# A change to a kernel

A Trainium2 kernel in raw Bass for eight cores. Each change is traced through the code before it is run; then its result is given, and at the end why.

## The inputs

From the reference program:

~~~python
kernel_name = 'mk_seq_preln_d1_jaxref_2048_bbc73f'
def setup_inputs(seed: int = 0):
    np.random.seed(seed)
    _w = jnp.asarray
    def _L0_attn_setup():
        import jax, jax.numpy as jnp
        import numpy as np
        B, T, D_IN, D_OUT = (2, 2048, 2048, 2048)
        N_HEADS, N_KV_HEADS = (32, 8)
        HEAD_DIM = D_OUT // N_HEADS
        N_REP = N_HEADS // N_KV_HEADS
        ROPE_BASE = 10000.0
        def _rope_freqs(head_dim, length, base=ROPE_BASE):
            theta = 1.0 / base ** (jnp.arange(0, head_dim, 2, dtype=jnp.float32) / head_dim)
            pos = jnp.arange(length, dtype=jnp.float32)
            freqs = jnp.outer(pos, theta)
            return (jnp.cos(freqs), jnp.sin(freqs))
        def _apply_rope(x, cos, sin):
            half = x.shape[-1] // 2
            x1, x2 = (x[..., :half], x[..., half:])
            c = cos[None, None, :, :]
            s = sin[None, None, :, :]
            return jnp.concatenate([x1 * c - x2 * s, x2 * c + x1 * s], axis=-1)
        key = jax.random.key(seed)
        ks = jax.random.split(key, 5)
        scale = 1.0 / np.sqrt(D_IN)
        return {'x': jax.random.normal(ks[0], (B, T, D_IN), dtype=jnp.float32), 'Wq': jax.random.normal(ks[1], (D_IN, D_OUT), dtype=jnp.float32) * scale, 'Wk': jax.random.normal(ks[2], (D_IN, N_KV_HEADS * HEAD_DIM), dtype=jnp.float32) * scale, 'Wv': jax.random.normal(ks[3], (D_IN, N_KV_HEADS * HEAD_DIM), dtype=jnp.float32) * scale, 'Wo': jax.random.normal(ks[4], (D_OUT, D_OUT), dtype=jnp.float32) * scale}
    _L0_attn_in = _L0_attn_setup()
    def _L0_ffn_setup():
        import jax, jax.numpy as jnp
        import numpy as np
        SEQ, BS, D, F, E = (1024, 2, 2048, 2048, 8)
        key = jax.random.key(seed)
        ks = jax.random.split(key, 8)
        s = 0.02
        return {'hidden_states': jax.random.normal(ks[0], (SEQ, BS, D), jnp.float32), 'router_w': jax.random.normal(ks[1], (D, E), jnp.float32) * s, 'gate_w': jax.random.normal(ks[2], (E, D, F), jnp.float32) * s, 'up_w': jax.random.normal(ks[3], (E, D, F), jnp.float32) * s, 'down_w': jax.random.normal(ks[4], (E, F, D), jnp.float32) * s, 'shared_gate_w': jax.random.normal(ks[5], (D, F), jnp.float32) * s, 'shared_up_w': jax.random.normal(ks[6], (D, F), jnp.float32) * s, 'shared_down_w': jax.random.normal(ks[7], (F, D), jnp.float32) * s}
    _L0_ffn_in = _L0_ffn_setup()
    _d = {
        "L0_attn_x": _L0_attn_in["x"],
        "L0_attn_Wq": _L0_attn_in["Wq"],
        "L0_attn_Wk": _L0_attn_in["Wk"],
        "L0_attn_Wv": _L0_attn_in["Wv"],
        "L0_attn_Wo": _L0_attn_in["Wo"],
        "L0_ffn_router_w": _L0_ffn_in["router_w"],
        "L0_ffn_gate_w": _L0_ffn_in["gate_w"],
        "L0_ffn_up_w": _L0_ffn_in["up_w"],
        "L0_ffn_down_w": _L0_ffn_in["down_w"],
        "L0_ffn_shared_gate_w": _L0_ffn_in["shared_gate_w"],
        "L0_ffn_shared_up_w": _L0_ffn_in["shared_up_w"],
        "L0_ffn_shared_down_w": _L0_ffn_in["shared_down_w"],
    }
    _x0 = _d["L0_attn_x"]
    _d["L0_attn_x"] = jax.random.normal(jax.random.fold_in(jax.random.key(seed), 1), (2, 4096, 2048), dtype=_x0.dtype)
    del _x0
    return _d
~~~

## The kernel

This version passes the check below. Parts that the changes do not touch are left out, as marked.

~~~python
import contextlib
import numpy as np
import ml_dtypes
import concourse.bass as bass
import concourse.mybir as mybir
from concourse.bass_utils import run_bass_kernel_spmd
F32 = mybir.dt.float32
BF16 = mybir.dt.bfloat16
AF = mybir.ActivationFunctionType
ALU = mybir.AluOpType
AX = mybir.AxisListType
BFNP = ml_dtypes.bfloat16
I32 = mybir.dt.int32
U8 = mybir.dt.uint8
D = 2048
T = 4096
NT = 1024
NDC = 16
NBLK = 8
BT = 512
NPAIR = 16
LAG = 3
NP = 6
KB = 1024
NE = 8
NSB = 15
NSL = NSB * 128
NC1 = 16
NC2 = 8
XLATE = 3
NU = 4
class Mem:
    def __init__(self, nc):
        def din(name, shape, dtype):
            return nc.dram_tensor(name, shape, dtype, kind="ExternalInput").ap()
        self.d_xbt = din("xbt", [D, T], F32)
        self.d_xot = din("xot", [D, NT], F32)
        self.d_wq = din("wq_l", [16, 128, 16, 128], F32)
        self.d_wk = din("wk_l", [128, 16, 512], F32)
        self.d_wv = din("wv_l", [128, 16, 512], F32)
        self.d_wo = din("wo_l", [4, 128, 16, 512], F32)
        self.d_rw = din("rw_l", [128, 128], F32)
        self.d_xtok = din("xtok", [NT, D], F32)
        self.d_wgu = din("wgu_l", [NE, NC1, 128, 4096], F32)
        self.d_wdn = din("wdn_l", [NE, NC2, 128, 4096], F32)
        self.d_sgu = din("sgu_l", [NC1, 128, 4096], F32)
        self.d_sdn = din("sdn_l", [NC2, 128, 4096], F32)
        self.d_id = din("identf", [128, 128], F32)
        self.d_idb = din("identb", [128, 128], BF16)
        self.d_ltri = din("ltri", [128, 128], BF16)
        self.d_tok = din("tokid", [128, 16], I32)
        self.d_rt = din("rotT", [128, 128], BF16)
        self.d_ck = din("crepk", [128, T], BF16)
        self.d_sk = din("srepk", [128, T], BF16)
        self.d_cq = din("crepq", [128, NT], BF16)
        self.d_sq = din("srepq", [128, NT], BF16)
        self.d_msk = din("cmask", [128, 64], BF16)
        self.d_cn = din("consts", [128, 40], F32)
        self.d_y = nc.dram_tensor("y", [NT, D], F32, kind="ExternalOutput").ap()
        def dram(name, shape, dtype):
            return nc.dram_tensor(name, shape, dtype, kind="Internal").ap()
        self.d_xln = dram("xln_dram", [NT, D], BF16)
        self.d_x1 = dram("x1_dram", [128, NC2 * 8 * 256], F32)
        self.d_res = dram("res_dram", [128, NC2 * 8 * 256], F32)
        self.d_slot = dram("slot_dram", [NSL, 2], I32)
        self.d_yc = [dram(f"yc_dram{c}", [NSL, 256], F32) for c in range(NC2)]
        base = (nc.sbuf_base + 31) // 32 * 32
        R0 = base
        R2 = R0 + 32 * KB
        R1 = R2 + 32 * KB
        R3 = R1 + 33 * KB
        R5 = R3 + 32 * KB
        RES = R5 + 13 * KB
        assert RES + 64 * KB <= nc.sbuf_base + nc.sbuf_bytes_remaining
        def at(name, shape, dtype, off):
            return nc.alloc_sbuf_tensor_at(name, shape, dtype, offset=off).ap()
        self.k_sb = at("k_sb", [128, 4 * T], BF16, R0)
        self.v_sb = at("v_sb", [128, 32 * 768], BF16, RES)
        self.xown = [at(f"xown{i}", [128, NDC * 512], BF16, R2 + 16 * KB * i) for i in range(2)]
        self.ctx_sb = at("ctx_sb", [128, NDC * NT], BF16, R3)
        cur = [R5]
        def r5(name, shape, dtype):
            off = (cur[0] + 31) // 32 * 32
            cur[0] = off + shape[1] * (2 if dtype == BF16 else 4)
            assert cur[0] <= R5 + 13 * KB
            return at(name, shape, dtype, off)
        self.consts = r5("consts_sb", [128, 40], F32)
        self.ident = r5("ident_sb", [128, 128], F32)
# ... lines 89 to 128 left out
        self.wo_sb = [at("wo_sb0", [128, NDC * 512], BF16, R2),
                      at("wo_sb1", [128, NDC * 512], BF16, R2 + 16 * KB),
                      at("wo_sb2", [128, NDC * 512], BF16, R0 + 16 * KB),
                      at("wo_sb3", [128, NDC * 512], BF16, RES + 48 * KB)]
        self.xt = [at(f"xt{i}", [128, D], F32, RES + 8 * KB * i) for i in range(3)]
        self.xln = [at(f"xln{i}", [128, D], BF16, W8 + 4 * KB * i) for i in range(2)]
        self.xlnT = at("xlnT", [128, NDC * NT], BF16, R1)
        SM = RES + 24 * KB
        self.bst = at("bst", [128, 24], F32, SM)
        self.mv = at("mv", [128, 2], F32, SM + 128)
        self.sd2 = at("sd2", [128, 1], F32, SM + 160)
        self.nmr = at("nmr", [128, 1], F32, SM + 192)
        self.w8 = at("w8", [128, 8], F32, SM + 224)
        self.mx8 = at("mx8", [128, 1], F32, SM + 256)
        self.cnt = at("cnt", [128, 64], F32, SM + 320)
        self.off = at("off", [128, 72], F32, SM + 640)
        self.nb = at("nb", [128, 8], F32, SM + 960)
        self.bs = at("bs", [128, 8], F32, SM + 1024)
        self.rk = at("rk", [128, 64], F32, SM + 1088)
        self.sl8 = at("sl8", [128, 8], F32, SM + 1408)
        self.ebf = at("ebf", [128, 16], F32, SM + 1472)
        self.places = at("places", [128, 64 * KB], U8, R0)
        self.ring = [self.places[:, 8 * KB * p:8 * KB * (p + 1)].bitcast(BF16) for p in range(8)]
        self.hsT = at("hsT", [128, NC1 * NT], BF16, R3)
        self.s1 = [at("s1_0", [128, 512], BF16, R1 + 32 * KB), r5("s1_1", [128, 512], BF16)]
        self.stg = [at(f"stg{i}", [128, 1024], F32, R1 + 4 * KB * i) for i in range(NU)]
        self.xsT = at("xsT", [128, NDC * NSL], BF16, RES)
        self.xrow = at("xrow", [128, D], BF16, RES + 60 * KB)
        self.hT = at("hT", [128, NC1 * NSL], BF16, R1)
        self.sl = [at(f"sl{i}", [128, 128], F32, W8 + 512 * i) for i in range(4)]
        self.h = [at(f"h{i}", [128, 128], BF16, W8 + 2 * KB + 256 * i) for i in range(4)]
        self.yst = [at(f"yst{i}", [128, 5 * 256], F32, RES + 5 * KB * i) for i in range(3)]
        self.yg = [at(f"yg{i}", [128, 8 * 256], F32, RES + 16 * KB + 8 * KB * i) for i in range(2)]
        self.rs = [at(f"rs{i}", [128, 8 * 256], F32, RES + 32 * KB + 8 * KB * i) for i in range(2)]
        with contextlib.ExitStack() as st:
            def ps(name, shape):
                return st.enter_context(nc.psum_tensor(name, shape, F32)).ap()
            self.ps_k = [ps(f"ps_k{i}", [128, 512]) for i in range(2)]
# ... lines 167 to 170 left out
        with contextlib.ExitStack() as st:
            def ps(name, shape):
                return st.enter_context(nc.psum_tensor(name, shape, F32)).ap()
# ... lines 174 to 176 left out
            self.ps_q = [ps(f"ps_q{i}", [128, 512]) for i in range(2)]
        with contextlib.ExitStack() as st:
            def ps(name, shape, dtype=F32):
                return st.enter_context(nc.psum_tensor(name, shape, dtype)).ap()
            self.ps_w = [ps(f"ps_w{i}", [128, 512]) for i in range(4)]
            self.ps_t = [ps(f"ps_t{i}", [128, 1024], BF16) for i in range(2)]
            self.ps_l = [ps(f"ps_l{i}", [128, 512]) for i in range(2)]
class Sems:
    NAMES = (
        "cn id rt msk ck wk wv x0 x1 x2 init dch "
        "sm sq ssq xc var sd rc kp ka kr kt kd vp ve "
        "wq0 wq1 qp qa qr q34 sc ex mk av cev cs "
        "k2 zero zs wo0 wo1 wo2 wo3 xi0 xi1 xi2 wm xa st rt2 rs2 xl tt xt0 xt1 "
        "x1s0 x1s1 x1s2 xls0 xls1 lg lgr oh rkp scr slt slf eb rwl rwc sca slr xr "
        "si hh da ul0 ul1 ul2 ul3 us0 us1 us2 us3 "
        "rg0 rg1 rg2 rg3 rg4 rg5 rg6 rg7 bk es ev tt2 dmm hv ye ys0 ys1 ys2 "
        "ga0 ga1 rl0 rl1 fa yo0 yo1"
    ).split()
    def __init__(self, nc):
        self.at = {n: nc.alloc_semaphore("s_" + n) for n in self.NAMES}
    def __getitem__(self, name):
        return self.at[name]
def gp_program(e, m, S):
    for n in range(NBLK + 2):
        if n == 1:
            e.dma_start(out=m.wk_sb.rearrange("p (c m) -> p c m", c=NDC), in_=m.d_wk).then_inc(S["wk"], 16)
            e.dma_start(out=m.wv_sb.rearrange("p (c m) -> p c m", c=NDC), in_=m.d_wv).then_inc(S["wv"], 16)
        if n >= 3:
            e.wait_ge(S["vp"], 4 * (n - 2))
        src = m.d_xbt[:, n * BT:(n + 1) * BT] if n < NBLK else m.d_xot[:, (n - NBLK) * BT:(n - NBLK + 1) * BT]
        e.dma_start(out=m.xring[(n + 1) % 3].rearrange("p (c t) -> p c t", c=NDC),
                    in_=src.rearrange("(c p) t -> p c t", p=128)).then_inc(S[f"x{(n + 1) % 3}"], 16)
    e.dma_start(out=m.rw_sb, in_=m.d_rw).then_inc(S["rwl"], 16)
    e.wait_ge(S["vp"], 4 * NBLK)
    for pair in range(NPAIR):
        if pair >= 2:
            e.wait_ge(S["qp"], 2 * (pair - 1))
        e.dma_start(out=m.wqslab[pair % 2].rearrange("p (c m) -> p c m", c=NDC),
                    in_=m.d_wq[pair]).then_inc(S[f"wq{pair % 2}"], 16)
        if pair == 11:
            e.wait_ge(S["sc"], 48 * 8)
            load_wo(e, m, S, 2)
    e.wait_ge(S["qp"], 2 * NPAIR - 1)
    load_wo(e, m, S, 0)
    e.wait_ge(S["qp"], 2 * NPAIR)
    load_wo(e, m, S, 1)
    e.wait_ge(S["cs"], 2 * NPAIR)
    load_wo(e, m, S, 3)
    def shared(k):
        src = m.d_sgu[k] if k < NC1 else m.d_sdn[k - NC1]
        e.dma_start(out=m.ring[k % 8], in_=src).then_inc(S[f"rg{k % 8}"], 16)
    e.wait_ge(S["sc"], 48 * NPAIR)
    shared(0)
    shared(1)
    e.wait_ge(S["wm"], 32)
    for k in range(2, 8):
        shared(k)
    e.wait_ge(S["slt"], 1)
    e.wait_ge(S["scr"], 1)
    e.wait_ge(S["zs"], 16)
    for i in range(8):
        e.indirect_dma_start(m.d_slot, bass.IndirectOffsetOnAxis(ap=m.idx[:, i:i + 1], axis=0),
                             m.pair_sb[:, 2 * i:2 * i + 2], None).then_inc(S["sca"], 16)
    e.wait_ge(S["slr"], 16)
    e.wait_ge(S["xls0"], 64)
    e.wait_ge(S["xls1"], 64)
    for j in range(3):
        e.wait_ge(S[f"x1s{j}"], (48, 48, 32)[j])
    def rows(b):
        if b >= 1:
            e.wait_ge(S["tt"], 16 + 2 * b)
        e.indirect_dma_start(m.xrow, None, m.d_xln,
                             bass.IndirectOffsetOnAxis(ap=m.slot_sb[:, 2 * b:2 * b + 1], axis=0)
                             ).then_inc(S["xr"], 16)
    rows(0)
    for k in range(NC1):
        e.wait_ge(S["rwc"], 2 * (k + 1))
        shared(8 + k)
        if 1 <= k - XLATE + 1 < NSB:
            rows(k - XLATE + 1)
    for b in range(NC1 - XLATE + 1, NSB):
        rows(b)
    for cc in range(NC1 + NC2):
        for ex in range(NE):
            if cc == 0:
                e.wait_ge(S["dmm"], 8 * (ex + 1))
            else:
                e.wait_ge(S["bk"], NSB * (cc - 1) + ex + 8)
            src = m.d_wgu[ex, cc] if cc < NC1 else m.d_wdn[ex, cc - NC1]
            e.dma_start(out=m.ring[ex], in_=src).then_inc(S[f"rg{ex}"], 16)
        if cc > NC1:
            gather_rows(e, m, S, cc - NC1 - 1)
    gather_rows(e, m, S, NC2 - 1)
def load_wo(e, m, S, dc):
    e.dma_start(out=m.wo_sb[dc].rearrange("p (c n) -> p c n", c=NDC), in_=m.d_wo[dc]).then_inc(S[f"wo{dc}"], 16)
def gather_rows(e, m, S, c):
    for j in range(3):
        e.wait_ge(S[f"ys{j}"], 16 * (c + 1))
    if c >= 2:
        e.wait_ge(S[f"yo{c % 2}"], 16 * (c // 2))
    else:
        e.wait_ge(S["bk"], NSB * NC1)
    for i in range(8):
        e.indirect_dma_start(m.yg[c % 2][:, i * 256:(i + 1) * 256], None, m.d_yc[c],
                             bass.IndirectOffsetOnAxis(ap=m.idx[:, i:i + 1], axis=0)
                             ).then_inc(S[f"ga{c % 2}"], 16)
def sp_program(e, m, S):
# ... lines 284 to 290 left out
    for n in range(NBLK + 2):
        if n >= 1:
            e.wait_ge(S["rc"], n)
        if n < NBLK:
            cs, sn = m.d_ck[:, n * BT:(n + 1) * BT], m.d_sk[:, n * BT:(n + 1) * BT]
        else:
            cs, sn = m.d_cq[:, (n - NBLK) * BT:(n - NBLK + 1) * BT], m.d_sq[:, (n - NBLK) * BT:(n - NBLK + 1) * BT]
        e.dma_start(out=m.ck_sb, in_=cs).then_inc(S["ck"], 16)
        e.dma_start(out=m.sk_sb, in_=sn).then_inc(S["ck"], 16)
    e.wait_ge(S["zero"], 1)
    e.dma_start(out=m.d_slot.rearrange("(b p) k -> p b k", p=128),
                in_=m.slot_sb.rearrange("p (b k) -> p b k", k=2)).then_inc(S["zs"], 16)
    e.wait_ge(S["av"], 48 * NPAIR)
    x1v = m.d_x1.rearrange("p (q i f) -> p q i f", q=NC2, i=8)
    def tile_in(i):
        e.dma_start(out=m.xt[i % 3], in_=m.d_xtok[i * 128:(i + 1) * 128, :]).then_inc(S[f"xi{i % 3}"], 16)
    for i in range(3):
        tile_in(i)
    for i in range(8):
        e.wait_ge(S["xa"], 4 * (i + 1))
        e.dma_start(out=x1v[:, :, i, :], in_=m.xt[i % 3].rearrange("p (q f) -> p q f", q=NC2)
                    ).then_inc(S[f"x1s{i % 3}"], 16)
        e.wait_ge(S["xl"], i + 1)
# ... lines 314 to 323 left out
    def half_in(u):
        e.dma_start(out=m.stg[u % NU], in_=m.d_x1[:, u * 1024:(u + 1) * 1024]).then_inc(S[f"ul{u % NU}"], 16)
# ... lines 326 to 333 left out
    for j in range(NU):
        e.wait_ge(S[f"us{j}"], 64)
    e.wait_ge(S["bk"], NSB * NC1)
    yv = m.d_y.rearrange("(i p) d -> p i d", p=128)
    def result(c):
        e.wait_ge(S["fa"], c + 1)
        e.dma_start(out=yv[:, :, c * 256:(c + 1) * 256], in_=m.yg[c % 2].rearrange("p (i f) -> p i f", i=8)
                    ).then_inc(S[f"yo{c % 2}"], 16)
    for c in range(NC2):
# ... lines 343 to 345 left out
        for j in range(3):
            e.wait_ge(S["ye"], NSB * c + 5 * (j + 1))
            e.dma_start(out=m.d_yc[c].rearrange("(b p) f -> p b f", p=128)[:, 5 * j:5 * j + 5, :],
                        in_=m.yst[j].rearrange("p (b f) -> p b f", b=5)).then_inc(S[f"ys{j}"], 16)
# ... lines 350 to 354 left out
def pe_program(e, m, S):
    def mm(out, lhsT, rhs, start, stop):
        return e.matmul(out, lhsT, rhs, start=start, stop=stop, skip_group_check=True)
    def sums(n):
        xb = m.xring[(n + 1) % 3]
        e.wait_ge(S[f"x{(n + 1) % 3}"], 16 * (n // 3 + 1))
        if n >= 1:
            e.wait_ge(S["xc"], n)
        for c in range(NDC):
            i = mm(m.ps_sum, m.ones_w, xb[:, c * BT:(c + 1) * BT], c == 0, c == NDC - 1)
        i.then_inc(S["sm"], 1)
    def squares(n):
        e.wait_ge(S["sq"], n + 1)
        if n >= 1:
            e.wait_ge(S["var"], n)
        for c in range(NDC):
            i = mm(m.ps_ssq, m.ones_w, m.xsq[:, c * BT:(c + 1) * BT], c == 0, c == NDC - 1)
        i.then_inc(S["ssq"], 1)
    def rotate(k):
        e.wait_ge(S["ka"], k + 1)
        if k >= 2:
            e.wait_ge(S["kt"], k - 1)
        mm(m.ps_r[k % 2], m.rt_sb, m.ka_t[k % 2], True, True).then_inc(S["kr"], 1)
    e.wait_ge(S["init"], 1)
    e.wait_ge(S["rt"], 16)
# ... lines 380 to 411 left out
    def q_part(pair, th, c):
        if c == 0:
            if th == 0:
                e.wait_ge(S[f"wq{pair % 2}"], 16 * (pair // 2 + 1))
            if pair >= 1:
                e.wait_ge(S["q34"], 2 * (pair - 1) + th + 1)
        i = mm(m.ps_q[th], m.wqslab[pair % 2][:, c * 128:(c + 1) * 128],
               m.xown[th][:, c * 512:(c + 1) * 512], c == 0, c == NDC - 1)
        if c == NDC - 1:
            i.then_inc(S["qp"], 1)
    def q_rotate(pair, th):
        e.wait_ge(S["qa"], 2 * pair + th + 1)
        mm(m.ps_q[th], m.rt_sb, m.qa, True, True).then_inc(S["qr"], 1)
    e.wait_ge(S["kd"], 4 * NBLK)
    e.wait_ge(S["ve"], 4 * NBLK)
# ... lines 427 to 432 left out
    for pair in range(NPAIR):
        kch = (3 - pair // 4) * T
        qs = m.qslot[pair % 2]
        for qb in range(2):
# ... lines 437 to 440 left out
            for g in range(nk + LAG):
                if g < nk:
                    lo = max(0, 32 * g - 512 * qb)
                    sc = m.ps_sc[n_sc % 2]
                    if n_sc >= 2:
                        e.wait_ge(S["ex"], n_sc - 1)
                    mm(sc[:, lo:512], m.k_sb[0:64, kch + g * 128: kch + (g + 1) * 128],
                       qs[0:64, qb * 512 + lo:(qb + 1) * 512], True, True)
                    mm(sc[:, 512 + lo:1024], m.k_sb[64:128, kch + g * 128: kch + (g + 1) * 128],
                       qs[64:128, qb * 512 + lo:(qb + 1) * 512], True, True).then_inc(S["sc"], 1)
                    n_sc += 1
                a = g - LAG
                if a >= 0:
                    lo = max(0, 32 * a - 512 * qb)
                    P = m.pslot[(first + a) % NP]
# ... lines 456 to 458 left out
                    else:
                        e.wait_ge(S["ex"], first + a + 1)
                    if a == 0 and blk >= 1:
                        e.wait_ge(S["cev"], blk)
# ... lines 463 to 466 left out
                if pair + 1 < NPAIR:
# ... lines 468 to 471 left out
                    if qb == 1 and g == 20:
                        q_rotate(pair + 1, 1)
    def turn(k, src, group):
        if k >= 2:
            e.wait_ge(S[f"xt{k % 2}"], k // 2)
        for j in range(8):
            c = 8 * group + j
            t = e.transpose(m.ps_t[k % 2][:, j * 128:(j + 1) * 128], src[:, c * 128:(c + 1) * 128], m.identb)
        t.then_inc(S["tt"], 1)
    def turn_tile(i):
        e.wait_ge(S["xl"], i + 1)
        turn(2 * i, m.xln[i % 2], 0)
        turn(2 * i + 1, m.xln[i % 2], 1)
    def route_tile(i):
        for j in range(2):
            e.wait_ge(S[f"xt{j}"], i + 1)
        if i >= 2:
            e.wait_ge(S["lgr"], i - 1)
        for c in range(NDC):
            t = mm(m.ps_l[i % 2][:, 0:8], m.xlnT[:, c * NT + i * 128: c * NT + (i + 1) * 128],
                   m.rw_sb[:, c * 8:(c + 1) * 8], c == 0, c == NDC - 1)
        t.then_inc(S["lg"], 1)
    e.wait_ge(S["cs"], 2 * NPAIR)
    e.wait_ge(S["k2"], 48)
    for i in range(8):
        for dc in range(4):
# ... lines 498 to 501 left out
            for c in range(NPAIR):
                t = mm(m.ps_w[dc], m.ctx_sb[:, c * NT + i * 128: c * NT + (i + 1) * 128],
                       m.wo_sb[dc][:, c * 512:(c + 1) * 512], c == 0, c == NPAIR - 1)
            t.then_inc(S["wm"], 1)
        if i >= 1:
            turn_tile(i - 1)
# ... lines 508 to 514 left out
    e.wait_ge(S["oh"], 8)
    mm(m.ps_l[0][:, 0:64], m.ltri, m.ohot, True, True)
    mm(m.ps_l[1][:, 0:64], m.ones_w, m.ohot, True, True).then_inc(S["rkp"], 1)
    def turn_rows(b):
        e.wait_ge(S["xr"], 16 * (b + 1))
        turn(16 + 2 * b, m.xrow, 0)
        turn(17 + 2 * b, m.xrow, 1)
    for k in range(NC1):
        e.wait_ge(S[f"rg{k % 8}"], 16 * (k // 8 + 1))
        w = m.ring[k % 8]
        for th in range(2):
            n = 2 * k + th
            if n >= 2:
                e.wait_ge(S["si"], n - 1)
            else:
                e.wait_ge(S["xa"], 32)
            for c in range(NDC):
                t = mm(m.ps_w[th], w[:, c * 256:c * 256 + 128],
                       m.xlnT[:, c * NT + th * 512: c * NT + (th + 1) * 512], c == 0, c == NDC - 1)
            if n >= 2:
                e.wait_ge(S["hh"], n - 1)
            for c in range(NDC):
                t = mm(m.ps_w[2 + th], w[:, c * 256 + 128:c * 256 + 256],
                       m.xlnT[:, c * NT + th * 512: c * NT + (th + 1) * 512], c == 0, c == NDC - 1)
            t.then_inc(S["rwc"], 1)
        if k >= XLATE:
            turn_rows(k - XLATE)
    e.wait_ge(S["hh"], 2 * NC1)
    for q in range(NC2):
        k = NC1 + q
        e.wait_ge(S[f"rg{k % 8}"], 16 * (k // 8 + 1))
        w = m.ring[k % 8]
        for i in range(8):
            n = 8 * q + i
            if n >= 4:
                e.wait_ge(S["da"], n - 3)
            for f in range(NC1):
                t = mm(m.ps_w[n % 4][:, 0:256], m.hsT[:, f * NT + i * 128: f * NT + (i + 1) * 128],
                       w[:, f * 256:(f + 1) * 256], f == 0, f == NC1 - 1)
            t.then_inc(S["dmm"], 1)
        if NC1 + q - XLATE < NSB:
            turn_rows(NC1 + q - XLATE)
    e.wait_ge(S["eb"], 1)
    place = []
    for b in range(NSB):
        r = e.alloc_register(f"place{b}")
        e.reg_load(r, m.eblk[0:1, b:b + 1])
        place.append(r)
    def block(n, b, rows):
        with e.register(f"at{n}") as r:
            e.reg_mov(r, place[b])
            v = e.snap(r, donate=True, min_val=0, max_val=7 * 16)
            start = e.lower_val(v * 512)
            for c in range(16):
                step = v * 512 + c * 512
                w = m.places[:, bass.ds(step, 512)].bitcast(BF16)
                t = mm(m.ps_w[n % 4][:, 0:256], rows[:, c * NSL + b * 128: c * NSL + (b + 1) * 128], w,
                       c == 0, c == 15)
                e.free_register(bass.RegisterHandle(name=t.ins.ins[0].regref, engine=mybir.EngineType.PE))
                if c > 0:
                    e.free_register(e.lower_val(step))
            e.free_register(start)
        t.then_inc(S["bk"], 1)
    def turn_h(n):
        c, b = n // NSB, n % NSB
        g = 4 * c + b // 4
        if b % 4 == 0:
            if g >= 2:
                e.wait_ge(S["hv"], g - 1)
        e.wait_ge(S["ev"], n + 1)
        t = e.transpose(m.ps_t[g % 2][:, (b % 4) * 128:(b % 4 + 1) * 128], m.h[n % 4], m.identb)
        t.then_inc(S["tt2"], 1)
    e.wait_ge(S["xt0"], 8 + NSB)
    e.wait_ge(S["xt1"], 8 + NSB)
    e.wait_ge(S["da"], 64)
    for cc in range(NC1 + NC2):
        if cc == NC1:
            turn_h(NSB * NC1 - 2)
            turn_h(NSB * NC1 - 1)
            e.wait_ge(S["hv"], 4 * NC1)
        for b in range(NSB):
            n = NSB * cc + b
            if b < NE:
                e.wait_ge(S[f"rg{b}"], 16 * (4 + cc))
            if cc < NC1:
                if n >= 4:
                    e.wait_ge(S["ev"], n - 3)
                block(n, b, m.xsT)
                if n >= 2:
                    turn_h(n - 2)
            else:
                k = n - NSB * NC1
                if k >= 4:
                    e.wait_ge(S["ye"], k - 3)
                block(n, b, m.hT)
def act_program(e, m, S):
    eps = m.consts[0:1, 2:3]
    def squares(n):
        e.wait_ge(S[f"x{(n + 1) % 3}"], 16 * (n // 3 + 1))
        if n >= 1:
            e.wait_ge(S["ssq"], n)
        e.activation(m.xsq, m.xring[(n + 1) % 3], AF.Square).then_inc(S["sq"], 1)
    def root(n):
        e.wait_ge(S["var"], n + 1)
        e.activation(m.rstd, m.rstd, AF.Sqrt, bias=m.consts[:, 2:3]).then_inc(S["sd"], 1)
# ... lines 620 to 639 left out
    def q_copy(pair, th):
        e.wait_ge(S["qp"], 2 * pair + th + 1)
        if 2 * pair + th >= 1:
            e.wait_ge(S["q34"], 2 * pair + th)
        e.copy(m.qa, m.ps_q[th]).then_inc(S["qa"], 1)
    for th in range(2):
        q_copy(0, th)
    n_ex = 0
    for pair in range(NPAIR):
        for qb in range(2):
            for g in range(16 * (qb + 1)):
                lo = max(0, 32 * g - 512 * qb)
                e.wait_ge(S["sc"], n_ex + 1)
                if n_ex >= NP:
                    e.wait_ge(S["av"], n_ex - NP + 1)
                e.activation(m.pslot[n_ex % NP].rearrange("p (h q) -> p h q", h=2)[:, :, lo:512],
                             m.ps_sc[n_ex % 2].rearrange("p (h q) -> p h q", h=2)[:, :, lo:512], AF.Exp,
                             bias=m.consts[:, 0:1]).then_inc(S["ex"], 1)
                n_ex += 1
                if qb == 1 and pair + 1 < NPAIR:
                    if g == 2:
                        q_copy(pair + 1, 0)
# ... lines 662 to 664 left out
    def norm_tile(i):
        e.wait_ge(S["st"], i + 1)
        e.activation(m.sd2, m.mv[:, 1:2], AF.Sqrt, bias=m.consts[:, 2:3]).then_inc(S["rt2"], 1)
        e.wait_ge(S["rs2"], i + 1)
        if i >= 2:
            e.wait_ge(S["tt"], 2 * (i - 1))
            e.wait_ge(S[f"xls{i % 2}"], 16 * (i // 2))
        e.activation(m.xln[i % 2], m.xt[i % 3], AF.Identity, bias=m.nmr, scale=m.sd2).then_inc(S["xl"], 1)
    def copy_tile(i):
        e.wait_ge(S["tt"], 2 * i + 2)
        e.copy(xT3[:, 8:16, i * 128:(i + 1) * 128], m.ps_t[1].rearrange("p (c t) -> p c t", c=8)).then_inc(S["xt1"], 1)
# ... lines 676 to 685 left out
    def copy_rows(b):
        e.wait_ge(S["tt"], 16 + 2 * b + 2)
        e.copy(xs3[:, 8:16, b * 128:(b + 1) * 128], m.ps_t[1].rearrange("p (c t) -> p c t", c=8)
               ).then_inc(S["xt1"], 1)
    for k in range(NC1):
        for th in range(2):
            n = 2 * k + th
            e.wait_ge(S["rwc"], n + 1)
            if n >= 2:
                e.wait_ge(S["hh"], n - 1)
            e.activation(m.s1[th], m.ps_w[th], AF.Silu).then_inc(S["si"], 1)
        if k >= XLATE:
            copy_rows(k - XLATE)
    for b in range(NC1 - XLATE, NSB):
        copy_rows(b)
    score = m.slot_sb.bitcast(F32)
    def copy_h(g):
        c, b0 = g // 4, 4 * (g % 4)
        w = 128 * min(4, NSB - b0)
        e.wait_ge(S["tt2"], NSB * c + b0 + w // 128)
        if g == 0:
            for j in range(NU):
                e.wait_ge(S[f"us{j}"], 64)
        e.copy(m.hT[:, c * NSL + b0 * 128: c * NSL + b0 * 128 + w], m.ps_t[g % 2][:, 0:w]).then_inc(S["hv"], 1)
    def copy_h_after(n):
        b = n % NSB
        if b % 4 == 3 or b == NSB - 1:
            copy_h(4 * (n // NSB) + b // 4)
    e.wait_ge(S["xls0"], 64)
    e.wait_ge(S["xls1"], 64)
    for n in range(NSB * NC1):
        b = n % NSB
        e.wait_ge(S["bk"], n + 1)
        if n >= 4:
            e.wait_ge(S["ev"], n - 3)
        e.activation(m.sl[n % 4], m.ps_w[n % 4][:, 0:128], AF.Silu,
                     scale=score[:, 2 * b + 1:2 * b + 2]).then_inc(S["es"], 1)
        if n >= 2:
            copy_h_after(n - 2)
    copy_h_after(NSB * NC1 - 2)
    copy_h_after(NSB * NC1 - 1)
    for n in range(NSB * NC2):
        c, b = n // NSB, n % NSB
        e.wait_ge(S["bk"], NSB * NC1 + n + 1)
        if c >= 1 and b % 5 == 0:
            e.wait_ge(S[f"ys{b // 5}"], 16 * c)
        e.copy(m.yst[b // 5][:, (b % 5) * 256:(b % 5 + 1) * 256],
               m.ps_w[(NSB * NC1 + n) % 4][:, 0:256]).then_inc(S["ye"], 1)
def dve_program(e, m, S):
    n_ch = 0
    def settle(i):
        nonlocal n_ch
        n_ch += 1
        i.then_inc(S["dch"], 1)
        e.wait_ge(S["dch"], n_ch)
    e.memset(m.ones_w, 1.0).then_inc(S["init"], 1)
    e.memset(m.slot_sb, 0).then_inc(S["zero"], 1)
    e.memset(m.v_sb, 1.0)
    e.wait_ge(S["cn"], 16)
    e.wait_ge(S["id"], 16)
    def centre(n):
        xb = m.xring[(n + 1) % 3].rearrange("p (c t) -> p c t", c=NDC)
        e.wait_ge(S["sm"], n + 1)
        settle(e.tensor_scalar(m.mean, m.ps_sum, m.consts[:, 1:2], None, ALU.mult))
        e.wait_ge(S["sq"], n + 1)
        mean_bc = m.mean.rearrange("p (c t) -> p c t", c=1).to_broadcast([128, NDC, 512])
        e.tensor_tensor(xb, xb, mean_bc, ALU.subtract).then_inc(S["xc"], 1)
    def spread(n):
        e.wait_ge(S["ssq"], n + 1)
        settle(e.tensor_tensor(m.rstd, m.mean, m.mean, ALU.mult))
        i = e.scalar_tensor_tensor(m.rstd, m.ps_ssq, m.consts[:, 1:2], m.rstd, ALU.mult, ALU.subtract)
        i.then_inc(S["var"], 1)
        e.wait_ge(S["sd"], n + 1)
        settle(e.reciprocal(m.rstd, m.rstd))
        e.wait_ge(S["ck"], 32 * (n + 1))
        if n < NBLK:
            e.tensor_tensor(m.crk, m.ck_sb, m.rstd, ALU.mult)
            e.tensor_tensor(m.srk, m.sk_sb, m.rstd, ALU.mult)
            if n >= 2:
                e.wait_ge(S["ve"], 4 * (n - 1))
            for j in range(4):
                i = e.scalar_tensor_tensor(m.rjunk, m.ident, 1.0, m.rstd[:, j * 128:(j + 1) * 128],
                                           ALU.mult, ALU.mult,
                                           accum_out=m.rcol[:, 4 * (n % 2) + j: 4 * (n % 2) + j + 1])
                if j < 3:
                    settle(i)
        else:
            th = n - NBLK
            sl = slice(th * 512, (th + 1) * 512)
            e.tensor_tensor(m.crq[:, sl], m.ck_sb, m.rstd, ALU.mult)
            i = e.tensor_tensor(m.srq[:, sl], m.sk_sb, m.rstd, ALU.mult)
        i.then_inc(S["rc"], 1)
        e.wait_ge(S["rc"], n + 1)
    centre(0)
    spread(0)
    for n in range(NBLK):
        centre(n + 1)
        for kc in range(4):
            k = 4 * n + kc
            e.wait_ge(S["ka"], k + 1)
            if k >= 1:
                e.wait_ge(S["kd"], k)
            e.tensor_tensor(m.kt3, m.ka_t[k % 2], m.crk, ALU.mult)
            e.wait_ge(S["kr"], k + 1)
            e.tensor_tensor(m.kt4, m.ps_r[k % 2], m.srk, ALU.mult).then_inc(S["kt"], 1)
            e.wait_ge(S["kt"], k + 1)
            e.tensor_tensor(m.k_sb[:, (3 - kc) * T + n * BT: (3 - kc) * T + (n + 1) * BT], m.kt3, m.kt4,
                            ALU.add).then_inc(S["kd"], 1)
        e.wait_ge(S["kd"], 4 * (n + 1))
        spread(n + 1)
    centre(NBLK + 1)
    spread(NBLK + 1)
    def q_rope(pair, th):
        sl = slice(th * 512, (th + 1) * 512)
        e.wait_ge(S["qr"], 2 * pair + th + 1)
        if 2 * pair + th >= 1:
            e.wait_ge(S["q34"], 2 * pair + th)
        e.tensor_tensor(m.t3h, m.qa, m.crq[:, sl], ALU.mult)
        settle(e.tensor_tensor(m.t4h, m.ps_q[th], m.srq[:, sl], ALU.mult))
        if pair >= 2:
            e.wait_ge(S["sc"], 48 * (pair - 1) - 32 * (1 - th))
        e.tensor_tensor(m.qslot[pair % 2][:, sl], m.t3h, m.t4h, ALU.add).then_inc(S["q34"], 1)
    def evict(blk):
        qb = blk % 2
        e.wait_ge(S["av"], 48 * (blk // 2) + (16, 48)[qb])
        e.tensor_copy(m.ca[qb], m.ps_ca)
        e.tensor_copy(m.cb[qb], m.ps_cb).then_inc(S["cev"], 1)
    def divide(blk):
        pair, qb = blk // 2, blk % 2
        e.wait_ge(S["cev"], blk + 1)
        if blk >= 1:
            e.wait_ge(S["cs"], blk)
        e.reciprocal(m.rc[0:64, :], m.ca[qb][64:128, :])
        settle(e.reciprocal(m.rc[64:128, :], m.cb[qb][0:64, :]))
        dst = m.ctx_sb[:, pair * NT + qb * 512: pair * NT + (qb + 1) * 512]
        e.tensor_tensor(dst[0:64, :], m.ca[qb][0:64, :], m.rc[0:64, :], ALU.mult)
        e.tensor_tensor(dst[64:128, :], m.cb[qb][64:128, :], m.rc[64:128, :], ALU.mult).then_inc(S["cs"], 1)
    e.wait_ge(S["msk"], 16)
    for th in range(2):
        q_rope(0, th)
    mk2 = m.msk_sb.rearrange("p (h q) -> p h q", h=2)
    for pair in range(NPAIR):
        for qb in range(2):
# ... lines 829 to 838 left out
            for v in range(16):
                n = 48 * pair + (0, 32)[qb] + v
                P = m.pslot[n % NP].rearrange("p (h q) -> p h q", h=2)[:, :, 32 * v:32 * v + 32]
                e.wait_ge(S["ex"], n + 1)
                e.tensor_tensor(P, P, mk2, ALU.mult).then_inc(S["mk"], 1)
                if qb == 1 and v == 6 and pair + 1 < NPAIR:
                    q_rope(pair + 1, 1)
# ... lines 846 to 849 left out
    def copy_tile(i):
        e.wait_ge(S["tt"], 2 * i + 1)
        e.tensor_copy(xT3[:, 0:8, i * 128:(i + 1) * 128], m.ps_t[0].rearrange("p (c t) -> p c t", c=8)
                      ).then_inc(S["xt0"], 1)
    def route_tile(i):
        lg = m.ps_l[i % 2][:, 0:8]
        e.wait_ge(S["lg"], i + 1)
        settle(e.reduce_max(m.gm[:, i:i + 1], lg, axis=AX.X))
        i1 = e.scalar_tensor_tensor(m.w8, lg, m.gm[:, i:i + 1], wts, ALU.is_equal, ALU.mult)
        i1.then_inc(S["lgr"], 1)
        e.wait_ge(S["lgr"], i + 1)
        settle(e.reduce_max(m.mx8, m.w8, axis=AX.X))
        e.tensor_scalar(m.ohot[:, i * 8:(i + 1) * 8], wts, m.mx8, None, ALU.is_equal).then_inc(S["oh"], 1)
        e.wait_ge(S["oh"], i + 1)
    for i in range(8):
        xt = m.xt[i % 3]
        e.wait_ge(S[f"xi{i % 3}"], 16 * (i // 3 + 1))
        for dc in range(4):
            sl = slice(dc * 512, (dc + 1) * 512)
            e.wait_ge(S["wm"], 4 * i + dc + 1)
            e.tensor_tensor(xt[:, sl], m.ps_w[dc], xt[:, sl], ALU.add).then_inc(S["xa"], 1)
            e.wait_ge(S["xa"], 4 * i + dc + 1)
            t = e.bn_stats(m.bst[:, dc * 6:(dc + 1) * 6], xt[:, sl])
        settle(t)
        e.bn_aggr(m.mv, m.bst).then_inc(S["st"], 1)
        e.wait_ge(S["rt2"], i + 1)
        settle(e.reciprocal(m.sd2, m.sd2))
        e.scalar_tensor_tensor(m.nmr, m.mv[:, 0:1], m.consts[:, 5:6], m.sd2, ALU.mult, ALU.mult).then_inc(S["rs2"], 1)
        if i >= 1:
            copy_tile(i - 1)
# ... lines 880 to 889 left out
    e.memset(m.bs, 0.0)
    e.memset(m.ebf, 0.0)
    settle(e.tensor_copy(m.cnt, m.ps_l[1][:, 0:64]))
    for i in range(8):
        settle(e.tensor_tensor(m.off[:, 8 * i + 8:8 * i + 16], m.off[:, 8 * i:8 * i + 8],
                               m.cnt[:, 8 * i:8 * i + 8], ALU.add))
    for k in range(1, 8):
        settle(e.scalar_tensor_tensor(m.nb, m.off[:, 64:72], m.consts[:, 16 + k:17 + k], m.nb,
                                      ALU.is_gt, ALU.add))
    for ex in range(7):
        settle(e.tensor_tensor(m.bs[:, ex + 1:ex + 2], m.bs[:, ex:ex + 1], m.nb[:, ex:ex + 1], ALU.add))
    settle(e.tensor_tensor(m.rk, m.rk, m.off[:, 0:64], ALU.add))
    rk3 = m.rk.rearrange("p (i x) -> p i x", i=8)
    settle(e.tensor_scalar(m.nb, m.bs, m.consts[:, 17:18], None, ALU.mult))
    settle(e.tensor_tensor(rk3, rk3, m.nb.rearrange("p (i x) -> p i x", i=1).to_broadcast([128, 8, 8]), ALU.add))
    settle(e.tensor_tensor(m.rk, m.rk, m.ohot, ALU.mult))
    settle(e.reduce_sum(m.sl8, rk3, axis=AX.X))
    e.tensor_copy(m.idx, m.sl8).then_inc(S["slt"], 1)
    for ex in range(NE):
        settle(e.scalar_tensor_tensor(m.ebf, m.consts[:, 24:40], m.bs[:, ex:ex + 1], m.ebf, ALU.is_ge, ALU.add))
    settle(e.tensor_scalar(m.ebf, m.ebf, 16.0, -16.0, ALU.mult, ALU.add))
    e.tensor_copy(m.eblk, m.ebf).then_inc(S["eb"], 1)
    xs3 = m.xsT.rearrange("p (c t) -> p c t", c=NDC)
    def copy_rows(b):
        e.wait_ge(S["tt"], 16 + 2 * b + 1)
        e.tensor_copy(xs3[:, 0:8, b * 128:(b + 1) * 128], m.ps_t[0].rearrange("p (c t) -> p c t", c=8)
                      ).then_inc(S["xt0"], 1)
    for k in range(NC1):
        for th in range(2):
            n = 2 * k + th
            e.wait_ge(S["si"], n + 1)
            e.tensor_tensor(m.hsT[:, k * NT + th * 512: k * NT + (th + 1) * 512], m.s1[th], m.ps_w[2 + th],
                            ALU.mult).then_inc(S["hh"], 1)
        if k >= XLATE:
            copy_rows(k - XLATE)
    for n in range(64):
        u = n // 4
        r = m.stg[u % NU][:, (n % 4) * 256:(n % 4 + 1) * 256]
        if n % 4 == 0:
            e.wait_ge(S[f"ul{u % NU}"], 16 * (u // NU + 1))
        e.wait_ge(S["dmm"], n + 1)
        e.tensor_tensor(r, m.ps_w[n % 4][:, 0:256], r, ALU.add).then_inc(S["da"], 1)
        if n % 8 == 7 and NC1 + n // 8 - XLATE < NSB:
            copy_rows(NC1 + n // 8 - XLATE)
    score = m.slot_sb.bitcast(F32)
    e.wait_ge(S["xls0"], 64)
    e.wait_ge(S["xls1"], 64)
    for n in range(NSB * NC1):
        b = n % NSB
        e.wait_ge(S["es"], n + 1)
        if n >= 4:
            e.wait_ge(S["tt2"], n - 3)
        e.scalar_tensor_tensor(m.h[n % 4], m.ps_w[n % 4][:, 128:256], score[:, 2 * b + 1:2 * b + 2],
                               m.sl[n % 4], ALU.mult, ALU.mult).then_inc(S["ev"], 1)
    for c in range(NC2):
        e.wait_ge(S[f"ga{c % 2}"], 128 * (c // 2 + 1))
        e.wait_ge(S[f"rl{c % 2}"], 16 * (c // 2 + 1))
        e.tensor_tensor(m.yg[c % 2], m.yg[c % 2], m.rs[c % 2], ALU.add).then_inc(S["fa"], 1)
def build_program():
    nc = bass.Bass("TRN2", target_bir_lowering=False)
    m = Mem(nc)
    S = Sems(nc)
    with nc.Block() as blk:
        @blk.sync
        def _(e):
            sp_program(e, m, S)
        @blk.gpsimd
        def _(e):
            gp_program(e, m, S)
        @blk.tensor
        def _(e):
            pe_program(e, m, S)
        @blk.scalar
        def _(e):
            act_program(e, m, S)
        @blk.vector
        def _(e):
            dve_program(e, m, S)
    return nc
_PROG = None
def _get_prog():
    global _PROG
    if _PROG is None:
        _PROG = build_program()
    return _PROG
def _rope_tables():
    theta = (1.0 / (np.float32(10000.0) **
                    (np.arange(0, 64, 2, dtype=np.float32) / np.float32(64.0))))
    pos = np.arange(T, dtype=np.float32)
    fr = np.outer(pos, theta).astype(np.float32)
    return np.cos(fr), np.sin(fr)
def _slab4(w):
    return np.ascontiguousarray(
        w.reshape(16, 128, 16, 128).transpose(2, 1, 0, 3))
def kernel(L0_attn_x, L0_attn_Wq, L0_attn_Wk, L0_attn_Wv, L0_attn_Wo,
# ... lines 985 to 989 left out
    crepk = np.tile(cosf.T, (4, 1)).astype(BFNP)
    srepk = np.tile(sinf.T, (4, 1)).astype(BFNP)
    ident = np.eye(128, dtype=np.float32)
    R = np.zeros((128, 128), dtype=np.float32)
# ... lines 994 to 1003 left out
    consts = np.tile(row, (128, 1))
# ... lines 1005 to 1019 left out
    def gate_up(g, u):
        both = np.stack([np.asarray(g, np.float32).reshape(-1, 16, 128, NC1, 128),
                         np.asarray(u, np.float32).reshape(-1, 16, 128, NC1, 128)], axis=4)
        return np.ascontiguousarray(both.transpose(0, 3, 2, 1, 4, 5)).reshape(-1, NC1, 128, 4096)
    def down(w):
        return np.ascontiguousarray(np.asarray(w, np.float32).reshape(-1, 16, 128, NC2, 256)
                                    .transpose(0, 3, 2, 1, 4)).reshape(-1, NC2, 128, 4096)
# ... lines 1027 to 1031 left out
    for c in range(8):
# ... lines 1033 to 1036 left out
        crepq = np.tile(cosf[own].T, (4, 1)).astype(np.float32) / 8.0
        srepq = np.tile(sinf[own].T, (4, 1)).astype(np.float32) / 8.0
        sarr = np.arange(128)[:, None]
        qarr = np.arange(32)[None, :]
        cmask = np.tile((sarr <= 4 * qarr + jj).astype(np.float32), (1, 2))
# ... lines 1042 to 1057 left out
~~~

## The check

Each version is built for the chip and then run in the instruction-level simulator with its race detector on. The run must end, and the outputs must be finite and agree with the reference within bounds. A version can fail by a data race, a semaphore race, a deadlock, NaN or inf, wrong values, a read of memory that it has not written, or a refusal by the build. The simulator fills memory that was never written with NaN and refuses most reads of bytes that still belong to an earlier tile.

## Change 1, to the kernel above

~~~diff
--- before.py
+++ after.py
@@ -11,7 +11,6 @@
 AX = mybir.AxisListType
 BFNP = ml_dtypes.bfloat16
 I32 = mybir.dt.int32
-U8 = mybir.dt.uint8
 D = 2048
 T = 4096
 NT = 1024
@@ -29,6 +28,14 @@
 NC2 = 8
 XLATE = 3
 NU = 4
+CAST_PAIR = 5
+N_CAST = 6 + CAST_PAIR * (NPAIR - 1) + 3 + 6 + NC1
+N_CAST1 = N_CAST - NE * NC2
+CASTS = [(cc, ex) for cc in range(NC1) for ex in sorted((0, 4, 2, 6, 1, 5, 3, 7)[
+    :N_CAST1 * (cc + 1) // NC1 - N_CAST1 * cc // NC1])]
+CASTS += [(cc, ex) for cc in range(NC1, NC1 + NC2) for ex in range(NE)]
+assert len(CASTS) == N_CAST
+CAST_AT = {c: k for k, c in enumerate(CASTS)}
 class Mem:
     def __init__(self, nc):
         def din(name, shape, dtype):
@@ -62,6 +69,7 @@
         self.d_xln = dram("xln_dram", [NT, D], BF16)
         self.d_x1 = dram("x1_dram", [128, NC2 * 8 * 256], F32)
         self.d_res = dram("res_dram", [128, NC2 * 8 * 256], F32)
+        self.d_cast = [dram(f"cast_dram{k}", [128, 4096], BF16) for k in range(N_CAST)]
         self.d_slot = dram("slot_dram", [NSL, 2], I32)
         self.d_yc = [dram(f"yc_dram{c}", [NSL, 256], F32) for c in range(NC2)]
         base = (nc.sbuf_base + 31) // 32 * 32
@@ -147,8 +155,9 @@
         self.rk = at("rk", [128, 64], F32, SM + 1088)
         self.sl8 = at("sl8", [128, 8], F32, SM + 1408)
         self.ebf = at("ebf", [128, 16], F32, SM + 1472)
-        self.places = at("places", [128, 64 * KB], U8, R0)
-        self.ring = [self.places[:, 8 * KB * p:8 * KB * (p + 1)].bitcast(BF16) for p in range(8)]
+        self.places = at("places", [128, 8 * 4096], BF16, R0)
+        self.places_at = R0
+        self.ring = [self.places[:, 4096 * p:4096 * (p + 1)] for p in range(8)]
         self.hsT = at("hsT", [128, NC1 * NT], BF16, R3)
         self.s1 = [at("s1_0", [128, 512], BF16, R1 + 32 * KB), r5("s1_1", [128, 512], BF16)]
         self.stg = [at(f"stg{i}", [128, 1024], F32, R1 + 4 * KB * i) for i in range(NU)]
@@ -189,7 +198,7 @@
         "k2 zero zs wo0 wo1 wo2 wo3 xi0 xi1 xi2 wm xa st rt2 rs2 xl tt xt0 xt1 "
         "x1s0 x1s1 x1s2 xls0 xls1 lg lgr oh rkp scr slt slf eb rwl rwc sca slr xr "
         "si hh da ul0 ul1 ul2 ul3 us0 us1 us2 us3 "
-        "rg0 rg1 rg2 rg3 rg4 rg5 rg6 rg7 bk es ev tt2 dmm hv ye ys0 ys1 ys2 "
+        "rg0 rg1 rg2 rg3 rg4 rg5 rg6 rg7 cast bk es ev tt2 dmm hv ye ys0 ys1 ys2 "
         "ga0 ga1 rl0 rl1 fa yo0 yo1"
     ).split()
     def __init__(self, nc):
@@ -197,6 +206,15 @@
     def __getitem__(self, name):
         return self.at[name]
 def gp_program(e, m, S):
+    n_cast = 0
+    def cast():
+        nonlocal n_cast
+        cc, ex = CASTS[n_cast]
+        if n_cast >= 2:
+            e.wait_ge(S["cast"], 16 * (n_cast - 1))
+        src = m.d_wgu[ex, cc] if cc < NC1 else m.d_wdn[ex, cc - NC1]
+        e.dma_start(out=m.d_cast[n_cast], in_=src).then_inc(S["cast"], 16)
+        n_cast += 1
     for n in range(NBLK + 2):
         if n == 1:
             e.dma_start(out=m.wk_sb.rearrange("p (c m) -> p c m", c=NDC), in_=m.d_wk).then_inc(S["wk"], 16)
@@ -206,6 +224,8 @@
         src = m.d_xbt[:, n * BT:(n + 1) * BT] if n < NBLK else m.d_xot[:, (n - NBLK) * BT:(n - NBLK + 1) * BT]
         e.dma_start(out=m.xring[(n + 1) % 3].rearrange("p (c t) -> p c t", c=NDC),
                     in_=src.rearrange("(c p) t -> p c t", p=128)).then_inc(S[f"x{(n + 1) % 3}"], 16)
+        if 3 <= n < 9:
+            cast()
     e.dma_start(out=m.rw_sb, in_=m.d_rw).then_inc(S["rwl"], 16)
     e.wait_ge(S["vp"], 4 * NBLK)
     for pair in range(NPAIR):
@@ -216,10 +236,17 @@
         if pair == 11:
             e.wait_ge(S["sc"], 48 * 8)
             load_wo(e, m, S, 2)
+        if pair >= 1:
+            for j in range(CAST_PAIR):
+                e.wait_ge(S["sc"], 48 * (pair - 1) + 8 * j + 1)
+                cast()
     e.wait_ge(S["qp"], 2 * NPAIR - 1)
     load_wo(e, m, S, 0)
     e.wait_ge(S["qp"], 2 * NPAIR)
     load_wo(e, m, S, 1)
+    for j in range(3):
+        e.wait_ge(S["sc"], 48 * (NPAIR - 1) + 8 * j + 1)
+        cast()
     e.wait_ge(S["cs"], 2 * NPAIR)
     load_wo(e, m, S, 3)
     def shared(k):
@@ -228,6 +255,9 @@
     e.wait_ge(S["sc"], 48 * NPAIR)
     shared(0)
     shared(1)
+    for i in range(6):
+        e.wait_ge(S["wm"], 4 * (i + 1))
+        cast()
     e.wait_ge(S["wm"], 32)
     for k in range(2, 8):
         shared(k)
@@ -252,12 +282,15 @@
     for k in range(NC1):
         e.wait_ge(S["rwc"], 2 * (k + 1))
         shared(8 + k)
+        cast()
         if 1 <= k - XLATE + 1 < NSB:
             rows(k - XLATE + 1)
     for b in range(NC1 - XLATE + 1, NSB):
         rows(b)
     for cc in range(NC1 + NC2):
         for ex in range(NE):
+            if (cc, ex) in CAST_AT:
+                continue
             if cc == 0:
                 e.wait_ge(S["dmm"], 8 * (ex + 1))
             else:
@@ -560,20 +593,23 @@
         r = e.alloc_register(f"place{b}")
         e.reg_load(r, m.eblk[0:1, b:b + 1])
         place.append(r)
+    at = e.alloc_register("step_at")
+    whole = e.lower_ap(m.places[:, 0:256])
     def block(n, b, rows):
-        with e.register(f"at{n}") as r:
-            e.reg_mov(r, place[b])
-            v = e.snap(r, donate=True, min_val=0, max_val=7 * 16)
-            start = e.lower_val(v * 512)
-            for c in range(16):
-                step = v * 512 + c * 512
-                w = m.places[:, bass.ds(step, 512)].bitcast(BF16)
-                t = mm(m.ps_w[n % 4][:, 0:256], rows[:, c * NSL + b * 128: c * NSL + (b + 1) * 128], w,
-                       c == 0, c == 15)
-                e.free_register(bass.RegisterHandle(name=t.ins.ins[0].regref, engine=mybir.EngineType.PE))
-                if c > 0:
-                    e.free_register(e.lower_val(step))
-            e.free_register(start)
+        e.reg_mov(at, place[b])
+        for c in range(16):
+            w = mybir.RegisterAccessPattern(ap=[[8 * 4096, 128], [1, 256]], dtype=BF16,
+                                            memsetref=whole.memsetref, regref=at.name,
+                                            is_regloc_offset=False, reg_ap_offset=at.name,
+                                            const_ap_offset=0, const_sub_tensor_id=0)
+            x = e.lower_ap(rows[:, c * NSL + b * 128: c * NSL + (b + 1) * 128])
+            out = e.lower_ap(m.ps_w[n % 4][:, 0:256])
+            t = e.add_instruction(mybir.InstMatmult(
+                name=e.bass.get_next_instruction_name(), ins=[w, x], outs=[out],
+                start_tensor_calc=c == 0, stop_tensor_calc=c == 15,
+                tile_size=(128, 128), tile_position=(0, 0), bass_skip_group_check=True))
+            if c < 15:
+                e.reg_add(at, at, 512)
         t.then_inc(S["bk"], 1)
     def turn_h(n):
         c, b = n // NSB, n % NSB
@@ -711,11 +747,20 @@
         b = n % NSB
         if b % 4 == 3 or b == NSB - 1:
             copy_h(4 * (n // NSB) + b // 4)
+    def load_cast(cc, ex):
+        if (cc, ex) in CAST_AT:
+            e.dma_start(out=m.ring[ex], in_=m.d_cast[CAST_AT[cc, ex]]).then_inc(S[f"rg{ex}"], 16)
+    e.wait_ge(S["cast"], 16 * N_CAST)
+    for ex in range(NE):
+        e.wait_ge(S["dmm"], 8 * (ex + 1))
+        load_cast(0, ex)
     e.wait_ge(S["xls0"], 64)
     e.wait_ge(S["xls1"], 64)
     for n in range(NSB * NC1):
         b = n % NSB
         e.wait_ge(S["bk"], n + 1)
+        if b >= 7:
+            load_cast(n // NSB + 1, b - 7)
         if n >= 4:
             e.wait_ge(S["ev"], n - 3)
         e.activation(m.sl[n % 4], m.ps_w[n % 4][:, 0:128], AF.Silu,
@@ -727,6 +772,8 @@
     for n in range(NSB * NC2):
         c, b = n // NSB, n % NSB
         e.wait_ge(S["bk"], NSB * NC1 + n + 1)
+        if b >= 7 and c + 1 < NC2:
+            load_cast(NC1 + c + 1, b - 7)
         if c >= 1 and b % 5 == 0:
             e.wait_ge(S[f"ys{b // 5}"], 16 * c)
         e.copy(m.yst[b // 5][:, (b % 5) * 256:(b % 5 + 1) * 256],
@@ -907,7 +954,7 @@
     e.tensor_copy(m.idx, m.sl8).then_inc(S["slt"], 1)
     for ex in range(NE):
         settle(e.scalar_tensor_tensor(m.ebf, m.consts[:, 24:40], m.bs[:, ex:ex + 1], m.ebf, ALU.is_ge, ALU.add))
-    settle(e.tensor_scalar(m.ebf, m.ebf, 16.0, -16.0, ALU.mult, ALU.add))
+    settle(e.tensor_scalar(m.ebf, m.ebf, 8.0 * KB, float(m.places_at - 8 * KB), ALU.mult, ALU.add))
     e.tensor_copy(m.eblk, m.ebf).then_inc(S["eb"], 1)
     xs3 = m.xsT.rearrange("p (c t) -> p c t", c=NDC)
     def copy_rows(b):
~~~

### Trace

1. The hunks in order:
- U8 is removed, and the CAST constants, list and index map are added.
- 106 DRAM buffers `d_cast` of [128,4096] BF16 are added.
- `places` becomes BF16 with `places_at = R0`, and `ring` is sliced in elements.
- A semaphore `cast` is added.
- The Pool program gets `cast()` at five sites and skips ring loads that are in `CAST_AT`.
- The PE `block` uses a hand-built register access pattern and a raw matmul instruction.
- ACT gets `load_cast` and a wait on `cast`.
- DVE scales `ebf` to byte addresses.

2. Counts. `N_CAST` = 6 + 5·15 + 3 + 6 + 16 = 106, and `N_CAST1` = 106 − 64 = 42. The per-cc counts telescope to 42: cc 0 gives 42//16 = 2, so experts 0 and 4; cc 1 gives 84//16 − 2 = 3, so experts 0, 2 and 4. With 64 down entries the list has 106, and the assert holds. The calls are n = 3..8 (6), pairs 1..15 with 5 each (75), then 3, 6 and 16. The last call has index 105, so nothing indexes past the list.

3. Layout of `places`. 8·4096 BF16 is 65536 bytes, the same as 64 KB of U8. Slot p starts at 8192·p bytes as before. No space changes. The printed code has no other U8 use; lines 89 to 128 are not printed.

4. Is the cast DMA legal? It is DRAM F32 to DRAM BF16, issued from Pool. The Trainium skill (DMA: Bandwidth & Descriptors) ties casting to SWDGE, which Pool is. ACT then moves BF16 to BF16 with no cast, which HWDGE allows. Shapes are [128,4096] on both sides.

5. Can Pool's new waits close a cycle? Pair 1 casts wait `sc` ≥ 1, 9, 17, 25, 33, which pair 0's 48 score steps supply. The slab for pair 2 follows them and is needed only in pair 1's attention. Pair 15 waits up to 48·14+33 = 705, within pair 14. The three after `load_wo(1)` wait 721, 729 and 737, all below 768. The six wait `wm` 4..24 after all four `load_wo` calls are issued, so PE can reach them. The last sixteen follow `rwc` waits already present. No cycle is found.

6. Does ACT stall something it feeds? `e.wait_ge(S["cast"], 16 * N_CAST)` comes after all 15 `copy_rows` calls, so `xt1` is complete for PE's shared down loop. `dmm` needs `da` from DVE, which needs SP loads, `dmm` and DVE's own copies; none waits for ACT past that point. The final `dmm` wait of 64 is met, and the loop continues.

7. Are ring slots overwritten early? Old Pool bound: `bk` ≥ NSB·(cc−1)+ex+8. ACT at n = 15·c + b has waited `bk` ≥ 15c+b+1 and loads (c+1, b−7); with ex = b−7 the old bound is 15c+b+1, equal. First trip: n = 7 loads (1,0) at `bk` ≥ 8. Last of phase one: n = 239 loads (16,7) at 240. In the down phase the bound is 240+15c+b+1, equal again, and the last set is (23,7). For cc 0 both engines use `dmm` 8·(ex+1). Each `rg{ex}` then has one load in flight: the earlier load's full count was waited for by PE before the matmul counted by `bk` or `dmm`. Increments from Pool and ACT on one semaphore are therefore ordered through that chain.

8. Pool's gathers. For cc ≥ 16 all loads are skipped, so Pool reaches `gather_rows(0)` earlier. It waits `ys0..2` and, for c < 2, `bk` ≥ 240, so the region shared with `xsT` is free. For c ≥ 2 it waits `yo`. Closed.

9. PE addressing. `ebf` counts 1..8, so 8192·ebf + R0 − 8192 gives R0 to R0+57344, exact in fp32. Sixteen steps of 512 bytes cover 256 BF16 each, 8192 in all, with 15 increments. The partition step is 32768 elements, the row of `places`, in dim 0, as the Trainium skill (SBUF — State Buffer) requires. The removed code read the moving operand's register from `t.ins.ins[0]`, so `ins=[w, x]` keeps the order. Start/stop flags and the output bank are unchanged. Whether a register with `is_regloc_offset=False` is taken as this byte address rests on the builder and is not settled by printed lines; the scaling in DVE matches that reading.

10. The DRAM data itself. ACT waits 16·106 = 1696, which is reached only when every cast is finished. All `d_cast` reads come after that, so no data race or unwritten read arises there.

11. The throttle on the same semaphore. `if n_cast >= 2: e.wait_ge(S["cast"], 16 * (n_cast - 1))`, followed by a DMA that adds 16. At n_cast = 2, casts 0 and 1 have been issued and 32 is the reachable total; the wait asks 16. Is cast 1 ordered after cast 0's completion? Cast 1 is issued without a wait on `cast`, since the guard starts at 2. Only `vp`, from PE, stands between them, and it does not depend on cast 0. At n_cast = 50 the wait is 784 with 800 reachable, so casts 48 and 49 may both be outstanding: cast 49 was issued after 768, which is reachable by a mixture of 47 and 48.

12. Which increments meet it? The skill's DMA page says two DMAs in flight sharing one semaphore can let a wait for 16·(k+1) pass on the later DMA's early engine completions, and that no order holds between DMAs across engines. So 16 can be met by 8 from cast 0 and 8 from cast 1. No buffer depends on this throttle, as each cast has its own destination, but the check names the wait itself. Other multi-DMA waits, such as `ck` 32, `sca` (eight increments), `ga` 128·k and `us` 64, ask for a full total or run on semaphores kept per slot; this one is the first that asks for a part.

13. Weighing. The throttle wait fits a semaphore race from cast 2 on, early in the kernel. The raw matmul's form is a smaller build risk. The race detector might treat one Pool queue's completions as ordered, in which case the version would pass. The forecast is a semaphore race at the `cast` wait.

Verdict before the run: it fails with a semaphore race (chance of passing: 36 in 100).

### Result

The version failed with a semaphore race.

~~~text
SemaphoreRace: Pool (I-400) waits for semaphore $194 s_cast >= 16, which can be met by Pool (I-394) (incremented it to 16) and also by Pool (I-397) (incremented it to 32): on hardware the wait may pass after either.
~~~

## Trying a fix

Steps 11 to 13 found this: I-394 and I-397 are casts 0 and 1 on `s_cast`, and I-400 is cast 2's wait for 16. Two alternating semaphores let each throttle wait ask for its semaphore's full issued total and keep two casts in flight.

~~~diff
--- before.py
+++ after.py
@@ -199,5 +199,5 @@
         "x1s0 x1s1 x1s2 xls0 xls1 lg lgr oh rkp scr slt slf eb rwl rwc sca slr xr "
         "si hh da ul0 ul1 ul2 ul3 us0 us1 us2 us3 "
-        "rg0 rg1 rg2 rg3 rg4 rg5 rg6 rg7 cast bk es ev tt2 dmm hv ye ys0 ys1 ys2 "
+        "rg0 rg1 rg2 rg3 rg4 rg5 rg6 rg7 cast0 cast1 bk es ev tt2 dmm hv ye ys0 ys1 ys2 "
         "ga0 ga1 rl0 rl1 fa yo0 yo1"
     ).split()
@@ -212,7 +212,7 @@
         cc, ex = CASTS[n_cast]
         if n_cast >= 2:
-            e.wait_ge(S["cast"], 16 * (n_cast - 1))
+            e.wait_ge(S[f"cast{n_cast % 2}"], 16 * (n_cast // 2))
         src = m.d_wgu[ex, cc] if cc < NC1 else m.d_wdn[ex, cc - NC1]
-        e.dma_start(out=m.d_cast[n_cast], in_=src).then_inc(S["cast"], 16)
+        e.dma_start(out=m.d_cast[n_cast], in_=src).then_inc(S[f"cast{n_cast % 2}"], 16)
         n_cast += 1
     for n in range(NBLK + 2):
@@ -751,5 +751,6 @@
         if (cc, ex) in CAST_AT:
             e.dma_start(out=m.ring[ex], in_=m.d_cast[CAST_AT[cc, ex]]).then_inc(S[f"rg{ex}"], 16)
-    e.wait_ge(S["cast"], 16 * N_CAST)
+    for j in range(2):
+        e.wait_ge(S[f"cast{j}"], 16 * ((N_CAST + 1 - j) // 2))
     for ex in range(NE):
         e.wait_ge(S["dmm"], 8 * (ex + 1))
~~~

Cast n waits for 16·(n // 2) on its own semaphore, exactly what the earlier casts of its parity add, so no other increment can meet the wait. ACT asks for 848 on each, 53 casts apiece. One more semaphore is allocated. The main remaining risk is a fault hidden behind the first, in the hand-built matmul operand or in the ring loads now shared by Pool and ACT. Chance of passing: 83 in 100.

The patched version stopped with an error in the simulator.

~~~text
RuntimeError: Attempt to update semaphore #186 s_rg0 but it's being used by a software dma
~~~

### A second try, on top of the first

The first try's cause held: the `s_cast` race is gone, and a fault that it hid now shows. `s_rg0`, number 186, is raised by Pool's software DMAs in `shared(0)`, `shared(8)` and `shared(16)`. Then `load_cast(0, 0)`, added by the change, has ACT raise it with a hardware DMA, which the simulator refuses. `CASTS` puts every expert on ACT sooner or later and Pool's shared loads raise every `rg`, so all eight `rg` semaphores have the slip; step 7 checked only their order. ACT's loads need their own eight, `hw0` to `hw7`. With k cast loads of expert b up to round cc, PE must wait for 16·k on `hw{b}` after an ACT load. After a Pool load it must wait for 16·(3 + cc + 1 − k) on `rg{b}`, three being shared loads.

~~~diff
--- before.py
+++ after.py
@@ -200,5 +200,6 @@
         "si hh da ul0 ul1 ul2 ul3 us0 us1 us2 us3 "
         "rg0 rg1 rg2 rg3 rg4 rg5 rg6 rg7 cast0 cast1 bk es ev tt2 dmm hv ye ys0 ys1 ys2 "
-        "ga0 ga1 rl0 rl1 fa yo0 yo1"
+        "ga0 ga1 rl0 rl1 fa yo0 yo1 "
+        "hw0 hw1 hw2 hw3 hw4 hw5 hw6 hw7"
     ).split()
     def __init__(self, nc):
@@ -632,5 +633,9 @@
             n = NSB * cc + b
             if b < NE:
-                e.wait_ge(S[f"rg{b}"], 16 * (4 + cc))
+                k = sum((j, b) in CAST_AT for j in range(cc + 1))
+                if (cc, b) in CAST_AT:
+                    e.wait_ge(S[f"hw{b}"], 16 * k)
+                else:
+                    e.wait_ge(S[f"rg{b}"], 16 * (4 + cc - k))
             if cc < NC1:
                 if n >= 4:
@@ -750,5 +755,5 @@
     def load_cast(cc, ex):
         if (cc, ex) in CAST_AT:
-            e.dma_start(out=m.ring[ex], in_=m.d_cast[CAST_AT[cc, ex]]).then_inc(S[f"rg{ex}"], 16)
+            e.dma_start(out=m.ring[ex], in_=m.d_cast[CAST_AT[cc, ex]]).then_inc(S[f"hw{ex}"], 16)
     for j in range(2):
         e.wait_ge(S[f"cast{j}"], 16 * ((N_CAST + 1 - j) // 2))
~~~

Each `rg` semaphore now belongs to Pool and each `hw` to ACT. PE still waits for the one load that fills the slot in each round, and the `bk` and `dmm` waits still order a slot's next load after that wait, whichever engine issues it. The eight extra semaphores end near number 220, inside 256. The unproven risk left is the hand-built register operand of the matmul, which no run has yet been shown to reach. Chance of passing: 82 in 100.

The patched version passed the check.

The passing run confirms that both refusals are gone and that `block` builds and runs as the change wrote it; the patched version was not run on a chip. The patch cures both faults. It keeps two casts in flight and every moved load, and gives up only nine more semaphores. The second message named only `s_rg0`, so no run tested the split for the other seven `rg` semaphores alone.

## Why change 1 failed

The deciding rule comes from the Trainium skill (DMA: Bandwidth & Descriptors): nothing orders DMAs across the 16 DMA engines, over which each cast may be spread, so a wait for part of what two DMAs in flight add to one semaphore can pass on increments of the later one. Before the change no such throttle existed.

The second rule is the simulator's own: here it refused ACT's hardware DMA an update of a semaphore that software DMAs use, although the two are ordered. Before the change every load into `m.ring` came from Pool, so each `rg` semaphore had one kind of DMA. `load_cast` broke that by moving loads to ACT, whose DMAs are HWDGE.

On a chip, passing early only loosens the limit on casts in flight. Every cast has its own `d_cast`, and ACT waited for all 1696 before reading, so by the code only the checker objects (not run).

The trace in hindsight. Steps 11 and 12 decided the forecast and hold: step 11 set 16 asked against 32 issued, and step 12 gave the rule.

The failure settles the doubt in step 13 that the detector "might treat one Pool queue's completions as ordered". The patched version keeps `block` as the change wrote it, which settles step 9's doubt about `is_regloc_offset=False` for the build and simulator.

Step 7 asked only whether the increments of Pool and ACT on `rg{ex}` are ordered. It did not ask whether a software and a hardware DMA may raise one semaphore, and the second run stopped on that. The patched version moves ACT's loads to `hw{ex}`.

In step 11 `vp` "from PE", and in step 12 the comparison with `sca` and `us`, rest partly on left-out lines.

To carry over. When a throttle lets two DMAs that share one semaphore be in flight, compare each wait with the total issued so far: a wait for less can be met by either DMA, unless the increments that it leaves out are ordered after the wait or after those that it counts. One semaphore per in-flight slot makes every wait of the throttle a full total. When a load moves from Pool to an engine whose DMAs are HWDGE while Pool's software DMAs still raise its semaphore, give it a semaphore of its own as well, even where the increments are ordered.
